# Scratch output and own-engine ordering of the ScalarE row-mean and row-variance passes in the graph-attention layernorm kernel

A Trainium2 kernel in raw Bass, reviewed for correctness before it was run.

## The reference

~~~python
import numpy as np
import jax
import jax.numpy as jnp
def _softmax(x, axis=-1):
    return jax.nn.softmax(x, axis=axis)
def _gelu(x):
    return jax.nn.gelu(x, approximate=True)
def _silu(x):
    return jax.nn.silu(x)
def _sigmoid(x):
    return jax.nn.sigmoid(x)
def _layernorm(x, axis=-1, eps=1e-05):
    m = jnp.mean(x, axis=axis, keepdims=True)
    v = jnp.var(x, axis=axis, keepdims=True)
    return (x - m) / jnp.sqrt(v + eps)
def _scatter_add(tgt, idx, src, axis=0):
    return tgt.at[idx].add(src)
def _segment_sum(src, seg, n):
    return jax.ops.segment_sum(src, seg, n)
kernel_name = 'mk_adj_resnorm_d1_adj_r2_68ea5c'
def setup_inputs(seed: int=0):
    np.random.seed(seed)
    _w = jnp.asarray
    def _rec_inputs():
        import jax
        import jax.numpy as jnp
        _gk = jax.random.key(seed)
        x = -0.0005207 + 1.001 * jax.random.normal(jax.random.fold_in(_gk, 1), (4096, 128), jnp.float32)
        _a = jax.random.bernoulli(jax.random.fold_in(_gk, 2), 0.000976562, (4096, 4096))
        _a = jnp.logical_or(_a, jnp.eye(4096, dtype=bool))
        _af = _a.astype(jnp.float32)
        adj = _af
        return (x, adj)
    x, adj = _rec_inputs()
    def _L0_gnn_setup():
        import jax, jax.numpy as jnp
        import numpy as np
        N = 4096
        D_IN = 128
        D_OUT = 128
        key = jax.random.key(seed)
        k_x, k_a, k_w, k_bias = jax.random.split(key, 4)
        x = jax.random.normal(k_x, (N, D_IN), dtype=jnp.float32)
        A_shape = jax.random.randint(k_a, (N, N), 0, 2).astype(jnp.float32)
        A_shape = A_shape.at[jnp.arange(N), jnp.arange(N)].set(1.0)
        lim = 1.0 / np.sqrt(D_IN)
        W = jax.random.uniform(k_w, (D_OUT, D_IN), jnp.float32, -lim, lim)
        bias = jax.random.uniform(k_bias, (D_OUT,), jnp.float32, -lim, lim)
        b = jnp.ones((1,), dtype=jnp.float32)
        return {'x': x, 'A_shape': A_shape, 'W': W, 'bias': bias, 'b': b}
    _L0_gnn_all = _L0_gnn_setup()
    _L0_gnn_in = {k: v for k, v in _L0_gnn_all.items() if k in ('W', 'bias', 'b')}
    del _L0_gnn_all
    return {'x': x, 'adj': adj, 'L0_gnn_W': _L0_gnn_in['W'], 'L0_gnn_bias': _L0_gnn_in['bias'], 'L0_gnn_b': _L0_gnn_in['b']}
def reference(x, adj, L0_gnn_W, L0_gnn_bias, L0_gnn_b):
    import jax
    import jax.numpy as jnp
    def _L0_gnn_ref(x, A_shape, W, bias, b):
        import jax, jax.numpy as jnp
        import numpy as np
        N = 4096
        D_IN = 128
        D_OUT = 128
        y = jnp.linalg.norm(x, axis=-1, keepdims=True)
        A = x @ x.T / (y @ y.T)
        A = A * b
        A = jnp.tanh(A / 8.0) * 8.0
        A = jnp.exp(A) * A_shape
        A = A / jnp.sum(A, axis=-1, keepdims=True)
        x = A @ x
        return x @ W.T + bias
    x = _layernorm(x + _L0_gnn_ref(x, adj, L0_gnn_W, L0_gnn_bias, L0_gnn_b), axis=-1)
    return x
_drawn_inputs = setup_inputs
def setup_inputs(seed=0):
    import zlib
    import numpy as np
    out = dict(_drawn_inputs(seed))
    spreads = {}
    factors = {}
    for name, (base, spread) in spreads.items():
        noise = np.random.default_rng([zlib.crc32(name.encode()), seed]).standard_normal(out[name].shape)
        drawn = base * np.exp(spread * noise) if base else spread * noise
        out[name] = jnp.asarray(drawn.astype(out[name].dtype))
    for name, factor in factors.items():
        out[name] = (out[name] * factor).astype(out[name].dtype)
    return out
~~~

## The kernel before

This version failed with a data race:

~~~text
RaceCondition: Single-core race (core 0)
WRITE(junk) without proper synchronization with prior op WRITE(junk) which is Activation instruction #56, but this WRITE is only synchronized with Activation instructions through #54.
Prior Instruction I-700 : ACT Activation wait:S[s_xb]>=1 out=[dt.float32@junk_set:[[128, 128], [1, 128]], dt.float32@xmean_set:[[32, 128], [1, 1]]] in=[dt.float32@xrow_set:[[4096, 128], [1, 128]], 0, 0.0078125, 0] func=ActivationFunctionType.Copy 
Current Instruction I-701 : ACT Activation out=[dt.float32@junk_set:[[128, 128], [1, 128]], dt.float32@xmean_set+1:[[32, 128], [1, 1]]] in=[dt.float32@xrow_set+128:[[4096, 128], [1, 128]], 0, 0.0078125, 0] func=ActivationFunctionType.Copy 
~~~

~~~python
import concourse.bass as bass
from concourse import mybir
from contextlib import ExitStack
def adj_attention_layernorm(nc, x, adj, w, bias, b, out):
    fp32 = mybir.dt.float32
    fp16 = mybir.dt.float16
    ALU = mybir.AluOpType
    ACT = mybir.ActivationFunctionType
    AX = mybir.AxisListType
    N, D = x.shape
    P = 128
    Q = 32
    B = 512
    NB = N // B
    C = B // P
    NC = N // P
    F = D - 1
    SPLIT = 2.0 ** 12
    EPS = 1e-5
    NEAR = 3
    UNITS = 1 + NEAR
    FAR = NB // 2
    ABLK = 1 + 2 * NEAR
    RING = ABLK
    LOAD = 16 * (P // Q)
    ctx = ExitStack()
    with ctx:
        def sb(name, shape, dt=fp32):
            return ctx.enter_context(nc.sbuf_tensor(name, shape, dt))
        def pb(name, shape, dt=fp32):
            return ctx.enter_context(nc.psum_tensor(name, shape, dt))
        def sem(name):
            return ctx.enter_context(nc.semaphore(name))
        xrow = sb("xrow", [P, NC, D])
        xs = sb("xs", [P, NC, D])
        xhi = sb("xhi", [P, NC, P], fp16)
        xlo = sb("xlo", [P, NC, P], fp16)
        v = sb("v", [P, NC, D])
        acc = sb("acc", [P, N])
        raw = [sb(f"raw{s}", [P, B // Q, P]) for s in range(RING)]
        dT = [sb(f"dT{s}", [P, C, B]) for s in range(2)]
        xT = [sb(f"xT{s}", [P, C, B]) for s in range(2)]
        E = [sb(f"E{s}", [P, C, B]) for s in range(2)]
        vJ = [sb(f"vJ{s}", [P, C, D]) for s in range(2)]
        vI = sb("vI", [P, C, D])
        xsT = [sb(f"xsT{s}", [P, B]) for s in range(2)]
        ident = sb("ident", [P, P])
        restore = sb("restore", [P, D + 1])
        wrow = sb("wrow", [P, P])
        wcT = sb("wcT", [P, P])
        wsum = sb("wsum", [P, 1])
        wmean = sb("wmean", [P, 1])
        bcol = sb("bcol", [P, 1])
        scale = sb("scale", [P, 1])
        biasb = sb("biasb", [P, D])
        ssq = sb("ssq", [P, NC])
        root = sb("root", [P, NC])
        nrm = sb("nrm", [P, NC])
        quo = sb("quo", [P, NC])
        rn = sb("rn", [P, NC])
        vn = sb("vn", [P, NC])
        rs = sb("rs", [P, NC])
        var = sb("var", [P, NC])
        std = sb("std", [P, NC])
        rstd = sb("rstd", [P, NC])
        xmean = sb("xmean", [P, NC])
        epsc = sb("epsc", [P, 1])
        o = [xs[:, C * s:C * s + C, :] for s in range(4)]
        y = [xs[:, C * s:C * s + C, :] for s in range(4, 8)]
        squares = [t[:, :, :].rearrange("p c n -> p (c n)").rearrange("p (j c n) -> p j c n", c=C, n=D)
                   for t in (dT[0], dT[1])]
        junk = sb("junk", [P, D])
        S = pb("S", [P, C, B])
        ET = [pb(f"ET{s}", [P, B]) for s in range(2)]
        accD = pb("accD", [P, B])
        accX = pb("accX", [P, B])
        s_x = [sem(f"s_x{h}") for h in range(2)]
        s_raw = [sem(f"s_raw{s}") for s in range(RING)]
        s_vJ = [sem(f"s_vJ{s}") for s in range(2)]
        s_out = [sem(f"s_out{s}") for s in range(4)]
        s_w = sem("s_w")
        s_b = sem("s_b")
        s_bias = sem("s_bias")
        s_const = sem("s_const")
        s_id = sem("s_id")
        s_sq = sem("s_sq")
        s_ssq = sem("s_ssq")
        s_root = sem("s_root")
        s_nrm = sem("s_nrm")
        s_xs = sem("s_xs")
        s_wT = sem("s_wT")
        s_wc = sem("s_wc")
        s_xT = sem("s_xT")
        s_hi = sem("s_hi")
        s_cpT = sem("s_cpT")
        s_loV = sem("s_loV")
        s_loP = sem("s_loP")
        s_z = sem("s_z")
        s_v = sem("s_v")
        s_S = sem("s_S")
        s_tanh = sem("s_tanh")
        s_E = sem("s_E")
        s_tr = sem("s_tr")
        s_ET = sem("s_ET")
        s_dmV = sem("s_dmV")
        s_dmP = sem("s_dmP")
        s_xm = sem("s_xm")
        s_dagg = sem("s_dagg")
        s_xagg = sem("s_xagg")
        s_addD = sem("s_addD")
        s_addX = sem("s_addX")
        s_vI = sem("s_vI")
        s_scale = sem("s_scale")
        s_xb = sem("s_xb")
        s_xmean = sem("s_xmean")
        s_xc = sem("s_xc")
        s_fT = sem("s_fT")
        s_rs = sem("s_rs")
        s_y = sem("s_y")
        s_ssy = sem("s_ssy")
        s_std = sem("s_std")
        s_rstd = sem("s_rstd")
        s_o = sem("s_o")
        block = ctx.enter_context(nc.Block())
        def block_of(J):
            return slice(C * J, C * J + C)
        def bc(t, J, n):
            return t[:, block_of(J)].unsqueeze(2).to_broadcast([P, C, n])
        def pairs_of(t, first, last):
            return t[:, :].rearrange("p (h j c) -> p h j c", h=2, c=C)[:, :, first:last, :]
        ring_uses = [0] * RING
        far_raw = []
        for k in range(2 * FAR):
            ring_uses[(k - 1) % RING] += 1
            far_raw.append(((k - 1) % RING, LOAD * ring_uses[(k - 1) % RING], k))
        def far_unit(k):
            return dict(g=k, I=k, J=k + FAR, pair=True, pairs=k + 1, group=k, opens=True, closes=True, slot=k % 2, turn=k // 2,
                        raw=far_raw[2 * k:2 * k + 2], new_I=True, vI=k + 1, early=k < 2)
        def near_unit(I, u, J=None):
            first = 2 * u - 1 if u else 0
            return dict(g=FAR + UNITS * I + u, I=I, J=J if J is not None else (I + u) & (NB - 1) if u else I, pair=u > 0,
                        pairs=FAR + NEAR * I + u, group=FAR + I, opens=u == 0, closes=u == NEAR, slot=u % 2,
                        turn=FAR // 2 + UNITS // 2 * I + u // 2,
                        raw=[(s, (I + ring_uses[s] + 1) * LOAD, 2 * FAR + ABLK * I + s)
                             for s in range(first, first + (2 if u else 1))],
                        new_I=u == 1, vI=FAR + I + 1, early=False)
        straight = [far_unit(k) for k in range(FAR)] + [near_unit(0, u) for u in range(UNITS)]
        last = [near_unit(NB - 1, u) for u in range(UNITS)]
        def place_of(t):
            return t["g"] if isinstance(t["g"], int) else None
        def final_of(J):
            two = S[:, 2 * (J % 2):2 * (J % 2) + 2, 0:2 * (D + 2)]
            return two.rearrange("p a (c n) -> p a c n", c=2)
        x_pairs = xrow[:, :, :].rearrange("p (h j c) d -> p h j c d", h=2, c=C)
        def run(engine, step):
            for k, t in enumerate(straight):
                step(t, straight[k - 1] if k >= 1 else None, straight[k - 2] if k >= 2 else None)
            J_regs = [engine.alloc_register(f"J{u}") for u in range(1, UNITS)]
            with engine.Fori(1, NB) as I:
                J = [I]
                for u in range(1, UNITS):
                    engine.reg_alu(J_regs[u - 1], I, u, ALU.add)
                    engine.reg_alu(J_regs[u - 1], J_regs[u - 1], NB - 1, ALU.bitwise_and)
                    J.append(engine.snap(J_regs[u - 1], min_val=0, max_val=NB - 1))
                line = [near_unit(I - 1, UNITS - 2), near_unit(I - 1, UNITS - 1)] + \
                       [near_unit(I, u, J[u]) for u in range(UNITS)]
                for k in range(2, len(line)):
                    step(line[k], line[k - 1], line[k - 2])
        def load_x(engine, half):
            for q in range(2 * half, 2 * half + 2):
                for c in range(C):
                    src = x.rearrange("(j q c r) d -> q c r j d", q=P // Q, c=C, r=Q)[q, c]
                    dst = xrow[Q * q:Q * q + Q, :, :].rearrange("p (j c) d -> p j c d", c=C)[:, :, c, :]
                    engine.dma_start(dst, src).then_inc(s_x[half], 16)
        @block.sync
        def _(sp):
            load_x(sp, 0)
            def load(place, rows, cols):
                slot, _, before = place
                if not isinstance(before, int) or before >= RING:
                    sp.wait_ge(s_tr, before - RING + 1)
                for q in range(P // Q):
                    src = adj[bass.ds(rows * B, B), bass.ds(cols * B + P * q, P)]
                    sp.dma_start(raw[slot][Q * q:Q * q + Q, :, :], src.rearrange("(i r) n -> r i n", r=Q)) \
                        .then_inc(s_raw[slot], 16)
            def step(t, p1, p2):
                load(t["raw"][0], t["I"], t["J"])
                if t["pair"]:
                    load(t["raw"][1], t["J"], t["I"])
            run(sp, step)
            for J in range(NB):
                sp.wait_ge(s_o, J + 1)
                for q in range(P // Q):
                    dst = out[J * B + P * q:J * B + P * q + P, :].rearrange("(c r) d -> r c d", r=Q)
                    sp.dma_start(dst, o[J % 4][Q * q:Q * q + Q, :, :]).then_inc(s_out[J % 4], 16)
            for s in range(4):
                sp.wait_ge(s_out[s], LOAD * (NB // 4))
        @block.gpsimd
        def _(pool):
            load_x(pool, 1)
            nc.gpsimd.memset(ident[:, :], 0.0).then_inc(s_id, 1)
            nc.gpsimd.memset(restore[:, :], 0.0).then_inc(s_id, 1)
            pool.wait_ge(s_id, 2)
            nc.gpsimd.affine_select(out=ident[:, :], in_=ident[:, :], compare_op=ALU.not_equal, fill=1.0, base=0,
                                    pattern=[[-1, P]], channel_multiplier=1).then_inc(s_id, 1)
            nc.gpsimd.affine_select(out=restore[:, 0:F], in_=restore[:, 0:F], compare_op=ALU.not_equal, fill=1.0,
                                    base=0, pattern=[[-1, F]], channel_multiplier=1).then_inc(s_id, 1)
            nc.gpsimd.memset(restore[:, F:D], -1.0).then_inc(s_id, 1)
            pool.wait_ge(s_id, 5)
            nc.gpsimd.affine_select(out=restore[:, F:D], in_=restore[:, F:D], compare_op=ALU.not_equal, fill=0.0,
                                    base=-F, pattern=[[0, 1]], channel_multiplier=1).then_inc(s_id, 1)
            nc.gpsimd.affine_select(out=restore[:, D:D + 1], in_=restore[:, D:D + 1], compare_op=ALU.not_equal,
                                    fill=1.0, base=-F, pattern=[[0, 1]], channel_multiplier=1).then_inc(s_id, 1)
            nc.gpsimd.memset(v[:, :, F:D], 1.0).then_inc(s_const, 1)
            nc.gpsimd.memset(acc[:, :], 0.0).then_inc(s_const, 1)
            nc.gpsimd.memset(epsc[:, :], EPS).then_inc(s_const, 1)
            def lower_part(k):
                pool.wait_ge(s_cpT, 2 * k + 2)
                rows = block_of(k + FAR)
                nc.gpsimd.tensor_tensor(xlo[:, rows, :].rearrange("p c n -> p (c n)"), xsT[1][:, :],
                                        xhi[:, rows, :].rearrange("p c n -> p (c n)"), ALU.subtract) \
                    .then_inc(s_loP, 1)
            lower_part(0)
            def step(t, p1, p2):
                pool.wait_ge(s_tr, t["raw"][0][2] + 1)
                pool.wait_ge(s_E, t["g"] * 2 + 2)
                for c in range(C // 2, C):
                    nc.gpsimd.tensor_tensor(dT[t["slot"]][:, c, :], E[t["slot"]][:, c, :], dT[t["slot"]][:, c, :],
                                            ALU.mult).then_inc(s_dmP, 1)
                k = place_of(t)
                if k is not None and k < FAR:
                    if k + 1 < FAR:
                        lower_part(k + 1)
                    if k == 0:
                        pool.wait_ge(s_xs, NB)
                        pool.wait_ge(s_bias, 16)
                    for J in (2 * k, 2 * k + 1):
                        part = xrow[:, block_of(J), :]
                        nc.gpsimd.tensor_tensor(part, part, biasb[:, :].unsqueeze(1).to_broadcast([P, C, D]),
                                                ALU.add).then_inc(s_xb, 1)
                elif k is not None:
                    for J in (2 * (k - FAR), 2 * (k - FAR) + 1):
                        pool.wait_ge(s_xmean, J + 1)
                        part = xrow[:, block_of(J), :]
                        nc.gpsimd.tensor_tensor(part, part, bc(xmean, J, D), ALU.subtract).then_inc(s_xc, 1)
            run(pool, step)
            for J in range(NB):
                pool.wait_ge(s_rstd, J + 1)
                if J >= 4:
                    pool.wait_ge(s_out[J % 4], LOAD * (J // 4))
                nc.gpsimd.tensor_tensor(o[J % 4][:, :, :], y[J % 4][:, :, :], bc(rstd, J, D), ALU.mult) \
                    .then_inc(s_o, 1)
        @block.scalar
        def _(act):
            act.dma_start(wrow[:, :], w[:, :]).then_inc(s_w, 16)
            act.dma_start(bcol[:, :], b.rearrange("(o n) -> o n", o=1).to_broadcast([P, 1])).then_inc(s_b, 16)
            act.dma_start(biasb[:, :], bias.rearrange("(o n) -> o n", o=1).to_broadcast([P, D])).then_inc(s_bias, 16)
            act.wait_ge(s_b, 16)
            nc.scalar.activation(scale[:, :], bcol[:, :], ACT.Copy, scale=1.0 / (8.0 * SPLIT * SPLIT)) \
                .then_inc(s_scale, 1)
            act.wait_ge(s_x[0], 16 * 2 * C)
            act.wait_ge(s_x[1], 16 * 2 * C)
            nc.scalar.activation(squares[0][:, 0:2], x_pairs[:, :, 0], ACT.Square).then_inc(s_sq, 1)
            nc.scalar.activation(squares[0][:, 2:4], x_pairs[:, 0, 1:3], ACT.Square).then_inc(s_sq, 1)
            act.wait_ge(s_ssq, 1)
            nc.scalar.activation(pairs_of(root, 0, 1), pairs_of(ssq, 0, 1), ACT.Sqrt).then_inc(s_root, 1)
            nc.scalar.activation(squares[1][:, 0:1], x_pairs[:, 0, 3:4], ACT.Square).then_inc(s_sq, 1)
            nc.scalar.activation(squares[1][:, 1:4], x_pairs[:, 1, 1:4], ACT.Square).then_inc(s_sq, 1)
            act.wait_ge(s_ssq, 5)
            nc.scalar.activation(pairs_of(root, 1, FAR), pairs_of(ssq, 1, FAR), ACT.Sqrt).then_inc(s_root, 1)
            def operands(k):
                for h in range(2):
                    act.wait_ge(s_xT, 2 * k + h + 1)
                    nc.scalar.activation(xhi[:, block_of(k + FAR * h), :].rearrange("p c n -> p (c n)"),
                                         S[:, h, :], ACT.Copy).then_inc(s_hi, 1)
                    if k >= 1 and h == 0:
                        act.wait_ge(s_z, 2 * k)
                        act.wait_ge(s_loV, k)
                        act.wait_ge(s_loP, k)
                    nc.scalar.activation(xsT[h][:, :], S[:, h, :], ACT.Copy).then_inc(s_cpT, 1)
            operands(0)
            act.wait_ge(s_scale, 1)
            act.wait_ge(s_const, 3)
            def copy_v(dst, blk, s_done):
                act.dma_start(dst[:, :, :], v[:, bass.ds(blk * C, C), :]).then_inc(s_done, 16)
            def step(t, p1, p2):
                if p1 is not None and p1["new_I"]:
                    if not isinstance(p1["pairs"], int) or p1["pairs"] > 1:
                        act.wait_ge(s_xagg, p1["pairs"] - 1)
                    copy_v(vI, p1["I"], s_vI)
                k = place_of(t)
                if k is not None and k < FAR:
                    act.wait_ge(s_v, 2 * k + 2)
                if not t["early"]:
                    act.wait_ge(s_dagg, p2["g"] + 1)
                copy_v(vJ[t["slot"]], t["J"], s_vJ[t["slot"]])
                for h in range(2):
                    half = S[:, 2 * h:2 * h + 2, :]
                    act.wait_ge(s_S, t["g"] * 2 + (h + 1))
                    nc.scalar.activation(half, half, ACT.Tanh, scale=scale[:, :]).then_inc(s_tanh, 1)
                    if h == 0 and not t["early"]:
                        act.wait_ge(s_dmV, p2["g"] * 2 + 2)
                        act.wait_ge(s_dmP, p2["g"] * 2 + 2)
                        act.wait_ge(s_ET, p2["pairs"] * C)
                    act.wait_ge(s_tanh, t["g"] * 2 + (h + 1))
                    nc.scalar.activation(E[t["slot"]][:, 2 * h:2 * h + 2, :], half, ACT.Exp, scale=8.0) \
                        .then_inc(s_E, 1)
                if k is not None and k + 1 < FAR:
                    operands(k + 1)
                if k is not None and k >= FAR:
                    for J in (2 * (k - FAR), 2 * (k - FAR) + 1):
                        act.wait_ge(s_xb, J + 1)
                        for m in range(C * J, C * J + C):
                            done = nc.scalar.activation(junk[:, :], xrow[:, m, :], ACT.Copy, scale=1.0 / D,
                                                        accum_out=xmean[:, m:m + 1])
                        done.then_inc(s_xmean, 1)
            run(act, step)
            for J in range(NB):
                act.wait_ge(s_y, J + 1)
                for c in range(C):
                    m = C * J + c
                    done = nc.scalar.activation(junk[:, :], y[J % 4][:, c, :], ACT.Square,
                                                accum_out=var[:, m:m + 1])
                done.then_inc(s_ssy, 1)
                act.wait_ge(s_ssy, J + 1)
                nc.scalar.activation(std[:, block_of(J)], var[:, block_of(J)], ACT.Sqrt, scale=1.0 / D,
                                     bias=epsc[:, :]).then_inc(s_std, 1)
        @block.vector
        def _(dve):
            def summed(where, what):
                nc.vector.tensor_reduce(where, what, axis=AX.X, op=ALU.add).then_inc(s_ssq, 1)
            def norms(first, last):
                part = lambda t: pairs_of(t, first, last)
                n = 5 if first else 0
                dve.wait_ge(s_root, 2 if first else 1)
                nc.vector.reciprocal(part(quo), part(root)).then_inc(s_nrm, 1)
                dve.wait_ge(s_nrm, n + 1)
                nc.vector.tensor_tensor(part(quo), part(quo), part(ssq), ALU.mult).then_inc(s_nrm, 1)
                dve.wait_ge(s_nrm, n + 2)
                nc.vector.tensor_tensor(part(quo), part(quo), part(root), ALU.add).then_inc(s_nrm, 1)
                dve.wait_ge(s_nrm, n + 3)
                nc.vector.tensor_scalar(part(vn), part(quo), 0.5 / SPLIT, None, ALU.mult).then_inc(s_nrm, 1)
                dve.wait_ge(s_nrm, n + 4)
                nc.vector.reciprocal(part(rn), part(vn)).then_inc(s_nrm, 1)
                dve.wait_ge(s_nrm, n + 5)
            def scaled(k):
                for J in (k, k + FAR):
                    nc.vector.tensor_tensor(xs[:, block_of(J), :], xrow[:, block_of(J), :], bc(rn, J, D), ALU.mult) \
                        .then_inc(s_xs, 1)
            def lower_part(k):
                dve.wait_ge(s_cpT, 2 * k + 1)
                nc.vector.tensor_tensor(xlo[:, block_of(k), :].rearrange("p c n -> p (c n)"), xsT[0][:, :],
                                        xhi[:, block_of(k), :].rearrange("p c n -> p (c n)"), ALU.subtract) \
                    .then_inc(s_loV, 1)
            def projected(k):
                for h in range(2):
                    J = k + FAR * h
                    dve.wait_ge(s_z, 2 * k + h + 1)
                    nc.vector.tensor_tensor(v[:, block_of(J), 0:F],
                                            S[:, 2 + h, :].rearrange("p (c n) -> p c n", n=D)[:, :, 0:F],
                                            bc(vn, J, F), ALU.mult).then_inc(s_v, 1)
            dve.wait_ge(s_sq, 1)
            summed(pairs_of(ssq, 0, 1)[:, :, 0], squares[0][:, 0:2])
            norms(0, 1)
            scaled(0)
            dve.wait_ge(s_sq, 2)
            summed(ssq[:, C:3 * C], squares[0][:, 2:4].rearrange("p j c n -> p (j c) n"))
            dve.wait_ge(s_sq, 3)
            summed(ssq[:, 3 * C:4 * C], squares[1][:, 0])
            dve.wait_ge(s_sq, 4)
            summed(ssq[:, 5 * C:7 * C], squares[1][:, 1:3].rearrange("p j c n -> p (j c) n"))
            summed(ssq[:, 7 * C:8 * C], squares[1][:, 3])
            dve.wait_ge(s_wT, 1)
            nc.vector.tensor_reduce(wsum[:, :], accD[:, 0:P], axis=AX.X, op=ALU.add).then_inc(s_wc, 1)
            dve.wait_ge(s_wc, 1)
            nc.vector.tensor_scalar(wmean[:, :], wsum[:, :], 1.0 / D, None, ALU.mult).then_inc(s_wc, 1)
            dve.wait_ge(s_wc, 2)
            nc.vector.tensor_scalar(wcT[:, :], accD[:, 0:P], wmean[:, 0:1], None, ALU.subtract).then_inc(s_wc, 1)
            lower_part(0)
            norms(1, FAR)
            scaled(1)
            projected(0)
            scaled(2)
            scaled(3)
            dve.wait_ge(s_const, 3)
            def transposes(place, dst):
                slot, arrived, _ = place
                dve.wait_ge(s_raw[slot], arrived)
                nc.vector.transpose(dst[:, :, :].rearrange("p c (k q r) -> p c q k r", q=P // Q, r=Q),
                                    raw[slot][:, :, :].rearrange("p i (c r) -> p c i r", r=Q)).then_inc(s_tr, 1)
            def add(total, rows, done):
                part = acc[:, bass.ds(rows * B, B)]
                nc.vector.tensor_tensor(part, total[:, :], part, ALU.add).then_inc(done, 1)
            def adds(p):
                if p["pair"]:
                    dve.wait_ge(s_xagg, p["pairs"])
                    if not isinstance(p["pairs"], int) or p["pairs"] > 1:
                        dve.wait_ge(s_addX, p["pairs"] - 1)
                        dve.wait_ge(s_addD, p["group"])
                    add(accX, p["J"], s_addX)
                if p["closes"]:
                    dve.wait_ge(s_dagg, p["g"] + 1)
                    dve.wait_ge(s_addX, p["pairs"])
                    if not isinstance(p["group"], int) or p["group"] > 0:
                        dve.wait_ge(s_addD, p["group"])
                    add(accD, p["I"], s_addD)
            def step(t, p1, p2):
                s = t["slot"]
                if not t["early"]:
                    dve.wait_ge(s_dagg, p2["g"] + 1)
                transposes(t["raw"][0], dT[s])
                if p2 is not None:
                    adds(p2)
                if t["pair"]:
                    if not t["early"]:
                        dve.wait_ge(s_xagg, p2["pairs"])
                    transposes(t["raw"][1], xT[s])
                dve.wait_ge(s_E, t["g"] * 2 + 1)
                dve.wait_ge(s_tr, t["raw"][-1][2] + 1)
                for c in range(C // 2):
                    nc.vector.tensor_tensor(dT[s][:, c, :], E[s][:, c, :], dT[s][:, c, :], ALU.mult) \
                        .then_inc(s_dmV, 1)
                if t["pair"]:
                    for c in range(C):
                        k = place_of(t)
                        if c == 2 and k is not None and k + 1 < FAR:
                            lower_part(k + 1)
                            projected(k + 1)
                        dve.wait_ge(s_ET, (t["pairs"] - 1) * C + (c + 1))
                        nc.vector.tensor_tensor(xT[s][:, c, :], ET[c % 2][:, :], xT[s][:, c, :], ALU.mult) \
                            .then_inc(s_xm, 1)
            run(dve, step)
            adds(last[-2])
            adds(last[-1])
            dve.wait_ge(s_xc, NB)
            for J in range(NB):
                sums = final_of(J)[:, :, :, D]
                dve.wait_ge(s_fT, J + 1)
                nc.vector.reciprocal(rs[:, block_of(J)].rearrange("p (a c) -> p a c", a=2), sums).then_inc(s_rs, 1)
                dve.wait_ge(s_rs, J + 1)
                if J >= 4:
                    dve.wait_ge(s_o, J - 3)
                for c in range(C):
                    m = C * J + c
                    done = nc.vector.scalar_tensor_tensor(y[J % 4][:, c, :], final_of(J)[:, c // 2, c % 2, 0:D],
                                                          rs[:, m:m + 1], xrow[:, m, :], ALU.mult, ALU.add)
                done.then_inc(s_y, 1)
                if J >= 1:
                    dve.wait_ge(s_std, J)
                    nc.vector.reciprocal(rstd[:, block_of(J - 1)], std[:, block_of(J - 1)]).then_inc(s_rstd, 1)
            dve.wait_ge(s_std, NB)
            nc.vector.reciprocal(rstd[:, block_of(NB - 1)], std[:, block_of(NB - 1)]).then_inc(s_rstd, 1)
        @block.tensor
        def _(pe):
            pe.wait_ge(s_id, 7)
            pe.wait_ge(s_w, 16)
            nc.tensor.transpose(accD[:, 0:P], wrow[:, :], ident[:, :]).then_inc(s_wT, 1)
            def transpose_x(k):
                if k >= 1:
                    pe.wait_ge(s_E, 2 * k)
                for h in range(2):
                    pe.wait_ge(s_xs, 2 * k + h + 1)
                    for c in range(C):
                        done = nc.tensor.transpose(S[:, h, P * c:P * c + P], xs[:, C * (k + FAR * h) + c, :],
                                                   ident[:, :])
                    done.then_inc(s_xT, 1)
            def project(k):
                if k == 0:
                    pe.wait_ge(s_wc, 3)
                for h in range(2):
                    pe.wait_ge(s_cpT, 2 * k + h + 1)
                    for c in range(C):
                        done = nc.tensor.matmul(S[:, 2 + h, P * c:P * c + P], xsT[h][:, P * c:P * c + P],
                                                wcT[:, :], start=True, stop=True)
                    done.then_inc(s_z, 1)
            transpose_x(0)
            project(0)
            def moving(part, blk):
                return part[:, bass.ds(blk * C, C), :].rearrange("p c n -> p (c n)")
            def cosines(t):
                k = place_of(t)
                if k is not None and k < FAR:
                    pe.wait_ge(s_cpT, 2 * k + 2)
                    pe.wait_ge(s_loV, k + 1)
                    pe.wait_ge(s_loP, k + 1)
                for c in range(C):
                    if k is not None and k < FAR and c == 2:
                        pe.wait_ge(s_v, 2 * k + 2)
                    if not (isinstance(t["g"], int) and t["g"] == 0) and c % 2 == 0:
                        pe.wait_ge(s_E, t["g"] * 2 - 1 + c // 2)
                    for n, (left, right) in enumerate(((xhi, xhi), (xhi, xlo), (xlo, xhi))):
                        done = nc.tensor.matmul(S[:, c, :], left[:, t["J"] * C + c, :], moving(right, t["I"]),
                                                start=n == 0, stop=n == 2)
                    if c % 2:
                        done.then_inc(s_S, 1)
            def aggregate_d(p):
                pe.wait_ge(s_vJ[p["slot"]], (p["turn"] + 1) * 16)
                if p["opens"] and not (isinstance(p["group"], int) and p["group"] == 0):
                    pe.wait_ge(s_addD, p["group"])
                for c in range(C):
                    if c == 0:
                        pe.wait_ge(s_dmV, p["g"] * 2 + 2)
                    if c == C // 2:
                        pe.wait_ge(s_dmP, p["g"] * 2 + 2)
                    done = nc.tensor.matmul(accD[:, :], vJ[p["slot"]][:, c, :], dT[p["slot"]][:, c, :],
                                            start=p["opens"] and c == 0, stop=p["closes"] and c == C - 1)
                done.then_inc(s_dagg, 1)
            def aggregate_x(p, h):
                if h == 0:
                    pe.wait_ge(s_vI, p["vI"] * 16)
                    if not isinstance(p["pairs"], int) or p["pairs"] > 1:
                        pe.wait_ge(s_addX, p["pairs"] - 1)
                    pe.wait_ge(s_xm, p["pairs"] * C)
                for c in range(2 * h, 2 * h + 2):
                    done = nc.tensor.matmul(accX[:, :], vI[:, c, :], xT[p["slot"]][:, c, :],
                                            start=c == 0, stop=c == C - 1)
                if h == 1:
                    done.then_inc(s_xagg, 1)
            def transpose_E(t, h):
                pe.wait_ge(s_E, t["g"] * 2 + 2)
                for k in range(2 * h, 2 * h + 2):
                    if k < 2:
                        if isinstance(t["pairs"], int) and t["pairs"] == 1:
                            pass
                        else:
                            pe.wait_ge(s_xm, (t["pairs"] - 1) * C - (1 - k))
                    else:
                        pe.wait_ge(s_xm, (t["pairs"] - 1) * C + (k - 1))
                    for c in range(C):
                        done = nc.tensor.transpose(ET[k % 2][:, P * c:P * c + P],
                                                   E[t["slot"]][:, c, P * k:P * k + P], ident[:, :])
                    done.then_inc(s_ET, 1)
            def step(t, p1, p2):
                cosines(t)
                if p1 is not None:
                    aggregate_d(p1)
                k = place_of(t)
                more = k is not None and k + 1 < FAR
                for h in range(2):
                    if more and h == 1:
                        project(k + 1)
                    if t["pair"]:
                        transpose_E(t, h)
                    if more and h == 0:
                        transpose_x(k + 1)
                    if p1 is not None and p1["pair"]:
                        aggregate_x(p1, h)
            run(pe, step)
            aggregate_d(last[-1])
            aggregate_x(last[-1], 0)
            aggregate_x(last[-1], 1)
            pe.wait_ge(s_addX, last[-1]["pairs"])
            pe.wait_ge(s_addD, last[-1]["group"] + 1)
            for J in range(NB):
                if J >= 2:
                    pe.wait_ge(s_y, J - 1)
                for c in range(C):
                    m = C * J + c
                    done = nc.tensor.matmul(final_of(J)[:, c // 2, c % 2, 0:D + 1], acc[:, P * m:P * m + P],
                                            restore[:, :], start=True, stop=True)
                done.then_inc(s_fT, 1)
def kernel(x, adj, L0_gnn_W, L0_gnn_bias, L0_gnn_b):
    import numpy as np
    import concourse.bacc as bacc
    from concourse.bass_utils import run_bass_kernel_spmd
    nc = bacc.Bacc("TRN2", target_bir_lowering=False, num_devices=1)
    arrays = dict(x=x, adj=adj, w=L0_gnn_W, bias=L0_gnn_bias, b=L0_gnn_b)
    arrays = {f"in_{k}": np.ascontiguousarray(a) for k, a in arrays.items()}
    ins = [nc.dram_tensor(k, a.shape, mybir.dt.from_np(a.dtype), kind="ExternalInput").ap() for k, a in arrays.items()]
    out = nc.dram_tensor("out", x.shape, mybir.dt.float32, kind="ExternalOutput").ap()
    adj_attention_layernorm(nc, *ins, out)
    return run_bass_kernel_spmd(nc, [arrays], core_ids=[0]).results[0]["out"]
~~~

## The change

The layernorm tail needs, per row, the mean of `x + bias` and the sum of squares of the residual. ScalarE produces both with `accum_out`, and the elementwise result goes to a throwaway tile. The change gives that tile one slice per chunk of a 512-row block, so the four activations of a block never share bytes. Waits on ScalarE's own completion counts, `s_xmean` and `s_ssy`, then order one block's use of the tile against the next.

~~~diff
--- before.py
+++ after.py
@@ -68,9 +68,9 @@
         o = [xs[:, C * s:C * s + C, :] for s in range(4)]
         y = [xs[:, C * s:C * s + C, :] for s in range(4, 8)]
         squares = [t[:, :, :].rearrange("p c n -> p (c n)").rearrange("p (j c n) -> p j c n", c=C, n=D)
                    for t in (dT[0], dT[1])]
-        junk = sb("junk", [P, D])
+        junk = sb("junk", [P, C, D])
         S = pb("S", [P, C, B])
         ET = [pb(f"ET{s}", [P, B]) for s in range(2)]
         accD = pb("accD", [P, B])
         accX = pb("accX", [P, B])
@@ -309,18 +309,21 @@
                     operands(k + 1)
                 if k is not None and k >= FAR:
                     for J in (2 * (k - FAR), 2 * (k - FAR) + 1):
                         act.wait_ge(s_xb, J + 1)
+                        if J >= 1:
+                            act.wait_ge(s_xmean, J)
                         for m in range(C * J, C * J + C):
-                            done = nc.scalar.activation(junk[:, :], xrow[:, m, :], ACT.Copy, scale=1.0 / D,
+                            done = nc.scalar.activation(junk[:, m % C, :], xrow[:, m, :], ACT.Copy, scale=1.0 / D,
                                                         accum_out=xmean[:, m:m + 1])
                         done.then_inc(s_xmean, 1)
             run(act, step)
+            act.wait_ge(s_xmean, NB)
             for J in range(NB):
                 act.wait_ge(s_y, J + 1)
                 for c in range(C):
                     m = C * J + c
-                    done = nc.scalar.activation(junk[:, :], y[J % 4][:, c, :], ACT.Square,
+                    done = nc.scalar.activation(junk[:, c, :], y[J % 4][:, c, :], ACT.Square,
                                                 accum_out=var[:, m:m + 1])
                 done.then_inc(s_ssy, 1)
                 act.wait_ge(s_ssy, J + 1)
                 nc.scalar.activation(std[:, block_of(J)], var[:, block_of(J)], ACT.Sqrt, scale=1.0 / D,
~~~

## The check

The check is the build for the chip, then a run in the instruction-level simulator with its race detector on. The run must end, and the outputs must be finite and agree with the reference within bounds. The ways it can end:

A. it passes
B. a data race: two accesses to the same memory (SBUF, PSUM or DRAM) that nothing orders, a PSUM bank conflict among them
C. a semaphore race: a wait that different increments can meet, or an increment or clear that is not ordered with a wait and can change what the wait sees
D. deadlock or hang: instructions wait on each other for ever, whether the build finds the cycle, the simulator stops, or the run times out
E. NaN or inf turns up in an output or on the way
F. wrong values: finite, but they differ from the reference by more than the check allows
G. a read of memory that was never written or still holds another tile's data, or an access out of bounds
H. the build refuses the kernel: no space, an operand or instruction that the hardware rules do not allow, or a check of the builder such as low-precision accumulation
I. the chip stops the program with an error

## The review, before the run

**`junk` (ScalarE only writes it, nobody reads it).** The old race was two activations writing one [128,128] tile with no wait between them.
- Within block J, `m` runs 4J..4J+3, so `m % C` is 0,1,2,3. The four outputs are disjoint 512-byte runs.
- Across blocks, `act.wait_ge(s_xmean, J)` precedes block J for J=1..7. The increment sits on the fourth activation of block J-1. The detector's "synchronized … through #54" shows that a wait on one activation covers the earlier activations of that engine, so one increment per four suffices.
- J=0 has no earlier writer.
- From mean pass to variance pass: `act.wait_ge(s_xmean, NB)` waits for 8. Steps k=4..7 give J=0..7, one increment each, so exactly 8.
- Inside the variance pass, the existing `act.wait_ge(s_ssy, J + 1)` before the Sqrt orders block J's four writes before block J+1's.

**`accum_out` columns.** `xmean[:, m:m+1]` and `var[:, m:m+1]` are neighbouring 4-byte columns written back to back. Unordered 4-byte neighbours already passed on Pool: the `restore[:, 0:F]` select is followed by the `restore[:, F:D]` memset with no wait. Pool reads `xmean` after `s_xmean >= J+1`; Sqrt reads `var` after `s_ssy`.

**New waits and deadlock.** Each new wait is on an increment that ScalarE issued earlier in program order. `s_xb` reaches 8 in Pool steps 0..3, before ScalarE's step 4 needs it. Pool's `s_xmean` wait in step k follows its own `s_dmP` increments for that step, so no cycle forms.

**`xrow`.** Pool adds bias after `s_xs >= 8`. ScalarE reads after `s_xb`, Pool subtracts after `s_xmean`, and VectorE reads after `s_xc >= 8`. The chain is complete.

**Code after the old stopping point, not shown to have run.**
- Ring: index k uses slot (k-1)%7 and waits `s_tr >= k-6`. Slot 6 is used at 0, 7 and 14, matching `ring_uses[6] = 2` and the third arrival at 192.
- `s_vI`: 4 far copies plus 8 near gives 12; the last consumer wants 12·16.
- `s_vJ`: turns 0,1, then 2+2I+u//2 per slot, contiguous.
- `s_xm` and `s_ET`: 4 per pair, 28 pairs. The diagonal unit carries the previous pair number, so its waits are already reachable.
- `s_addX` ends at 28 and `s_addD` at 12, as the final PE waits ask. The loop's adds stop at near(7,1); `adds(last[-2])` and `adds(last[-1])` finish the rest.
- `accD` opens a group only after `s_addD >= group`; `accX` restarts after `s_addX >= pairs - 1`.
- Tail: `final_of(J)` alternates bank pairs, and PE waits `s_y >= J-1`. `y[J%4]` is rewritten after `s_o >= J-3`, and that chain passes through ScalarE's Square. `o[J%4]` is rewritten after `s_out >= 64`. The final SP wait is 128 per slot, two blocks each.

**Space.** `junk` grows from 512 B to 2 KiB per partition. The total is about 200 KiB, against the roughly 208 KiB the Trainium skill's SBUF page gives as usable. PSUM is unchanged at 4+2+1+1 = 8 banks.

**Uninitialised reads.** Final matmuls write columns 0..128 of each 130-wide slot; the readers use 0:128 and 128. Each has `start=True`, and disjoint columns need no accumulation.

**Numerics.** The mean is a sum scaled by 1/128. Centred `wcT` makes the aggregate zero-mean, and `restore` rebuilds feature 127 as minus the sum of the others. Variance is sum/128 + eps. The row and column permutation agrees among the `x` load, the 32×32 transposes and the store.

**Least trust.** The `Fori` body deserves the least: register-valued waits, and `(I + u) & (NB - 1)` on a loop value feeding `add(accX, p["J"], …)`. It builds, and its arithmetic is right on paper: near(I-1,2) gives (I+1)&7. The old failure came before the loop mattered.

Chances: A 87%, B 5%, C 1%, D 2%, E 0.5%, F 3%, G 0.5%, H 0.5%, I 0.5%.

Forecast: A.

## The result

The version passed the check.

## Why

The evidence that decides is the earlier run. It stopped at two ScalarE activations that both wrote all of `junk`, with `xmean_set` and `xmean_set+1` as their accumulator columns. Those are m=0 and m=1 of block J=0.

**Where the old run stood.** Count what ScalarE issues, DMA starts included.
- The opening takes 1 to 10 and `operands(0)` takes 11 to 14.
- Step 0 takes 15 to 23, step 1 24 to 33, step 2 34 to 43 and step 3 44 to 49.
- Step 4 issues two DMAs (50, 51), then Tanh, Exp, Tanh, Exp (52 to 55), then the first mean copy, 56.

This fits the report's "instruction #56". It also makes "#54" the second Tanh, whose completion `act.wait_ge(s_tanh, t["g"] * 2 + (h + 1))` waits for before the second Exp. That wait on #54 also covered #53, the first Exp, which increments `s_E` instead. So in the detector's account a wait on a later ScalarE activation covers the earlier activations, and one `s_xmean` increment per four activations is enough for it.

**Inside a block.** `junk[:, m % C, :]` gives m=4J..4J+3 the slices 0 to 3, so nothing needs ordering. The `accum_out` columns are distinct too. Using `m` without `% C` would leave the four-slice tile at m=4.

**Between blocks.** Each of steps 4 to 7 runs two blocks. Within a step only `act.wait_ge(s_xb, J + 1)` stood between them. Pool raises `s_xb` in steps 0 to 3 with no wait on the mean copies. `act.wait_ge(s_xmean, J)` closes this: J=1 waits for the increment on m=3. With slices but without that wait, m=4 would rewrite slice 0 with nothing ordering it after m=0 (not run). Writing `J + 1` there would make ScalarE wait before block J for an increment issued only at that block's end, a hang (not run).

From an odd block to the next even one, the `s_tanh` waits of the following step already give the order. The same holds for `act.wait_ge(s_xmean, NB)` after the loop, since the `Fori` body waits on many later Tanh instructions. Read this way, the slices and the waits at J=1, 3, 5 and 7 carry the fix and the other new waits are cheap cover. No run leaves them out.

**The variance pass.** `junk[:, c, :]` again splits the four Squares. The existing `act.wait_ge(s_ssy, J + 1)` orders them before the Sqrt that reads `var` and before the next block's slices. `s_ssy` is on the fourth Square. Had the four Squares kept writing one shared slice, the same race would have come back at c=1 (not run).

**Counts.** J runs 0 to 7 with one `s_xmean` increment each, so `NB` = 8 is reached exactly. Every new wait looks back in ScalarE's own order, so it adds no cycle.

**Space.** `junk` grows from 512 B to 2 KiB per partition, about 200 KiB in all, and the build accepted it.

**The rest.** The failing pair lies in step 4, before the `Fori`. The loop and the tail that follow it in ScalarE's program are first shown to hold by this pass: register-valued waits, `adds(last[-2])`, the final matmuls and the stores. Their counts agree on paper (12 `vI` copies, `s_addX` 28, `s_addD` 12), but no run isolates them.

The evidence does not settle whether the old overlap could ever have changed a result. `junk` is never read, so by the code it could not.

## On a chip

The pass does not show the chip's Sqrt and Exp accuracy, which the Trainium skill's "ScalarE: Activation LUTs" page reports as inside budget but far from fp32-exact (up to 58 and 165 ULP on [1,2)). The accumulator outputs are waited for before use (`s_xmean`, `s_ssy`), so the code does not rely on same-engine order alone there. No chip run is shown.

## The review in hindsight

The forecast was right. The deciding step was reading "synchronized … through #54" as proof that a wait on one ScalarE activation covers the earlier activations, so that one increment on the fourth activation orders all four. Checking `m % C` and the count of 8 then closed the named race. It also went on through ring, copies, groups and tail, which mattered because the earlier run had stopped in step 4.

Two places could have been tighter. The review did not say what #54 is. Counting ScalarE's issues shows it to be the second Tanh of step 4, under an `s_tanh` wait, which supports the coverage rule with more than the wording. Read with the `s_tanh` waits, that rule suggests that of the new waits those at odd J are the ones needed for order (not run). Neither gap touched the outcome.

## What to carry to other kernels

A scratch output that nobody reads is still a write: off TensorE, two instructions of one engine that write the same bytes need a wait, an explicit drain or separate slices under the race detector. When a scratch tile is cut into slices, find the first trip where a slice comes round again and name the wait that stands there. Check that such a self-wait asks only for counts issued earlier in the same engine's order. In a raced report, count out the "synchronized through" instruction; it helps to find which wait the detector credited and how far it reaches.
